# Smooth-quantised gated block, then top-2 LoRA mixture-of-experts feed-forward layer

A Trainium2 kernel in raw Bass, and a series of changes to it. Each change is traced through the code, then its result is given.

The kernel first runs two rounds of smoothed, rounded products per batch in the PSUM banks `A[0]` to `A[7]`, then computes routing, then walks expert tiles of 128 token pairs through `pX`, `pG`, `pU`, `pT` and `pY`. Each engine has its own block, and all order between engines comes from counted semaphores. Weights come in as chunks through the four-slot ring `raw`: the sync engine loads chunk n after `s_wlo` n - 3, the scalar engine's `split` writes the high part and raises `s_whi`, and the GPSIMD engine's `lo` writes the remainder and raises `s_wlo`. In the expert part the GPSIMD engine gathers rows, the tensor engine transposes and multiplies, and the scalar and vector engines evacuate PSUM, pipelined over tiles. At the end the two result rows of every token are loaded, weighted by `share` and added into `xs_all`, which is stored.

## The inputs

The reference program's inputs, by name, type and shape:

~~~text
x: float32 [4, 256, 256]
fside_BxS2xS2_0: float32 [4, 256, 256]
ctx_1024: float32 [4, 256, 128]
g_xattn: float32 [1]
g_ffn: float32 [1]
L0_ffn_expert_wealth: float32 [8]
L0_ffn_conf_W: float32 [8, 256]
L0_ffn_conf_b: float32 [8]
L0_ffn_base_gate: float32 [256, 896]
L0_ffn_base_up: float32 [256, 896]
L0_ffn_base_down: float32 [896, 256]
L0_ffn_gate_A: float32 [8, 256, 64]
L0_ffn_gate_B: float32 [8, 64, 896]
L0_ffn_up_A: float32 [8, 256, 64]
L0_ffn_up_B: float32 [8, 64, 896]
L0_ffn_down_A: float32 [8, 896, 64]
L0_ffn_down_B: float32 [8, 64, 256]
~~~

## The kernel

This version passes the check below. Parts that the changes do not touch are left out, as marked.

~~~python
from contextlib import ExitStack
import concourse.bass as bass
from concourse import mybir
ALU = mybir.AluOpType
ACT = mybir.ActivationFunctionType
F32 = mybir.dt.float32
F32R = mybir.dt.float32r
I32 = mybir.dt.int32
U32 = mybir.dt.uint32
BF16 = mybir.dt.bfloat16
AX_X = mybir.AxisListType.X
P = 128
EPS = 1e-6
LN_EPS = 1e-5
QMAX = 127.0
ROUND = 1.5 * 2.0 ** 23
BIG = 3.0e38
GE = 2
def pair_tiles(pairs, groups):
    return (pairs + groups * (P - 1)) // P
def products_of(m):
    def split_product(outs, hi, lo, whi, wlo, first, last):
        n = len(outs)
        for i in range(n):
            m.matmul(outs[i], hi, whi[i], start=first, stop=False, skip_group_check=True)
        for i in range(n):
            m.matmul(outs[i], hi, wlo[i], start=False, stop=False, skip_group_check=True)
        for i in range(n):
            ins = m.matmul(outs[i], lo, whi[i], start=False, stop=last, skip_group_check=True)
        return ins
    return split_product
def build(nc, x, fside, ctxw, g_xattn, g_ffn, wealth, conf_W, conf_b,
          base_gate, base_up, base_down, gate_A, gate_B, up_A, up_B, down_A, down_B, xn, gun, yg, out):
    NB, S, H = x.shape
    I2 = ctxw.shape[2]
    E, _, R = gate_A.shape
    I = base_gate.shape[1]
    ER = E * R
    SCALING = 16.0 / 64.0
    TB = S // P
    NT = NB * TB
    HC, EC, IC = H // P, ER // P, I // P
    IH = I // 2
    K = 2
    NG = K * NT
    PAIRS = NG * P
    G = E // GE
    GR = GE * R
    PT = pair_tiles(PAIRS, G)
# ... lines 50 to 53 left out
    with stack:
        def sem(name):
            return stack.enter_context(nc.semaphore(name))
        def sb(name, shape, dt=F32, scope=stack):
            return scope.enter_context(nc.sbuf_tensor(name, shape, dt))
        def ps(name, shape, dt=F32, scope=stack):
            return scope.enter_context(nc.psum_tensor(name, shape, dt))
# ... lines 61 to 69 left out
        WdB_hi = sb("WdB_hi", [P, G, H], F32R)
        WdB_lo = sb("WdB_lo", [P, G, H], F32R)
        RING, RW = 4, 512
        raw = sb("raw", [P, RING, RW])
        gid = sb("gid", [1, PT], I32)
        dest = sb("dest", [P, PT], I32)
        tok = sb("tok", [P, PT], I32)
        mask = sb("mask", [P, PT, GE])
        share = sb("share", [P, K, NT])
        gates = sb("gates", [P, 2])
        base_scope = ExitStack()
        Wbase_hi = sb("Wbase_hi", [P, 2, HC, I], F32R, base_scope)
        Wbase_lo = sb("Wbase_lo", [P, 2, HC, I], F32R, base_scope)
        part1 = ExitStack()
        with part1:
            def s1(name, shape, dt=F32):
                return sb(name, shape, dt, part1)
            ones = s1("ones", [P, P])
            bst = s1("bst", [P, NT, 6])
# ... lines 89 to 168 left out
            def s2(name, shape, dt=F32):
                return sb(name, shape, dt, part2)
# ... lines 171 to 194 left out
        with psum:
            A = [ps(f"bank{i}", [P, 512], F32, psum) for i in range(8)]
# ... lines 197 to 239 left out
        s_direct = sem("s_direct")
        s_xT, s_xhi, s_xlo = sem("s_xT"), sem("s_xhi"), sem("s_xlo")
        s_A, s_xac, s_xaT, s_xahi, s_xalo = sem("s_A"), sem("s_xac"), sem("s_xaT"), sem("s_xahi"), sem("s_xalo")
        s_g, s_u, s_silu, s_h = sem("s_g"), sem("s_u"), sem("s_silu"), sem("s_h")
        s_hT, s_hhi, s_hlo = sem("s_hT"), sem("s_hhi"), sem("s_hlo")
        s_Wd = sem("s_Wd")
        s_down, s_zc, s_zT, s_zhi, s_zlo, s_y, s_yc = (sem("s_downp"), sem("s_zc"), sem("s_zT"), sem("s_zhi"), sem("s_zlo"),
                                                       sem("s_y"), sem("s_yc"))
        d_rows = [sem(f"d_rows{b}") for b in range(NB)]
        s_out1, s_second, d_out = sem("s_out1"), sem("s_second"), sem("d_out")
        s_sum = [sem(f"s_sum{b}") for b in range(NB)]
        chunks = []
        def view(n):
            return raw[:, n % RING, :]
        def add(moves, hi, lo, width):
            chunks.append((moves, hi, lo, width))
        def add_rows(source, hi, lo):
            for i in range(2):
                cols = slice(i * IH, (i + 1) * IH)
                add([(view(len(chunks))[:, 0:IH], source[:, cols])], hi[:, cols], lo[:, cols], IH)
# ... lines 260 to 262 left out
        CH_BASE = len(chunks)
# ... lines 264 to 267 left out
        CH_A = len(chunks)
# ... lines 269 to 271 left out
        CH_B = len(chunks)
# ... lines 273 to 275 left out
        CH_DA = len(chunks)
# ... lines 277 to 285 left out
                Wd_hi[:, c0:c1, 0:H], Wd_lo[:, c0:c1, 0:H], w)
        NCH = len(chunks)
        landed = []
        for n in range(NCH):
            landed.append((landed[n - RING] if n >= RING else 0) + 16 * len(chunks[n][0]))
        PRE = NT - 2
        def results(b, k):
            g0 = (k * NT + TB * b) * P
            return yg[g0:g0 + TB * P, :].rearrange("(t p) h -> p t h", p=P)
        block = stack.enter_context(nc.Block())
        @block.sync
        def _(sp):
            xv = x.rearrange("b (j p) h -> p (b j) h", p=P)
            for b in range(NB):
                sp.dma_start(xs_all[:, 2 * b:2 * b + 2, :], xv[:, 2 * b:2 * b + 2, :]).then_inc(d_x[b], 16)
            for n, (moves, _, _, _) in enumerate(chunks):
                if n >= RING:
                    sp.wait_ge(s_wlo, n - RING + 1)
                for dst, src in moves:
                    sp.dma_start(dst, src).then_inc(d_raw[n % RING], 16)
            sp.wait_ge(d_y, 16 * PT)
            for b in range(NB):
                for k in range(K):
                    sp.dma_start(yr[:, k, TB * b:TB * (b + 1), :], results(b, k)).then_inc(d_rows[b], 16)
            ov = out.rearrange("b (j p) h -> b p j h", p=P)
            for b in range(NB):
                sp.wait_ge(s_sum[b], 1)
                sp.dma_start(ov[b], xs_all[:, TB * b:TB * (b + 1), :]).then_inc(d_out, 16)
            sp.wait_ge(d_out, 16 * NB)
        @block.gpsimd
        def _(pool):
            g = nc.gpsimd
            g.memset(ident[:, :], 0.0).then_inc(s_zero, 1)
            g.memset(ones[:, :], 1.0).then_inc(s_ones, 1)
            pool.wait_ge(s_zero, 1)
            g.affine_select(out=ident[:, :], in_=ident[:, :], compare_op=ALU.not_equal, fill=1.0, base=0,
                            pattern=[[-1, P]], channel_multiplier=1).then_inc(s_ident, 1)
            pool.wait_ge(s_ident, 1)
            g.tensor_copy(identb[:, :], ident[:, :]).then_inc(s_identb, 1)
            g.memset(before[:, :], 1.0).then_inc(s_before0, 1)
            pool.wait_ge(s_before0, 1)
            g.affine_select(out=before[:, :], in_=before[:, :], compare_op=ALU.is_ge, fill=0.0, base=-1,
                            pattern=[[1, P]], channel_multiplier=-1).then_inc(s_before, 1)
            pool.wait_ge(s_before, 1)
            g.tensor_copy(beforeb[:, :], before[:, :]).then_inc(s_before, 1)
            g.memset(onesb[:, :], 1.0).then_inc(s_onesb, 1)
# ... lines 332 to 338 left out
            def split_lo(n):
                _, hi, lo, width = chunks[n]
                src = raw[:, n % RING, 0:width]
                if n >= CH_1:
                    src = src.rearrange("p (c h) -> p c h", h=H)
                pool.wait_ge(s_whi, n + 1)
                g.tensor_tensor(lo, src, hi, ALU.subtract).then_inc(s_wlo, 1)
            lo_done = [0]
            def lo(count):
                for _ in range(count):
                    split_lo(lo_done[0])
                    lo_done[0] += 1
            def spread(n, factors):
                return (diag[:, 0:n, :], ident[:, :].unsqueeze(1).to_broadcast([P, n, P]), factors.unsqueeze(2).to_broadcast([P, n, P]),
                        ALU.mult)
            lo(4)
            pool.wait_ge(s_srs, 4)
            for b in range(NB):
                for w in range(2):
                    if b >= 1:
                        pool.wait_ge(s_bc, 2 * b - 1 + w)
                    g.tensor_tensor(diag[:, 2 * w:2 * w + 2, :], ident[:, :].unsqueeze(1).to_broadcast([P, HC, P]),
                                    s_rs[:, w, b, :].unsqueeze(2).to_broadcast([P, HC, P]), ALU.mult).then_inc(s_diag, 1)
            lo(4)
            for b in range(NB):
                pool.wait_ge(s_inv1, b + 1)
                if b == 0:
                    pool.wait_ge(s_bc, 2 * NB)
                else:
                    pool.wait_ge(s_wbc, b)
                g.tensor_tensor(*spread(2, sc1[:, b, 2:4])).then_inc(s_diagw, 1)
                lo(1 if b < 2 else 3)
            for b in range(NB):
                pool.wait_ge(s_sg, b + 1)
                g.tensor_tensor(q2[:, b, 0:2, :], hq[:, b % 2, :, 0:I2], hq[:, b % 2, :, I2:2 * I2], ALU.mult).then_inc(s_a, 1)
            pool.wait_ge(s_wbc, NB)
            pool.wait_ge(s_srs2, 1)
            for b in range(NB):
                if b >= 1:
                    pool.wait_ge(s_bc2, b)
                g.tensor_tensor(*spread(2, s_rs2[:, :, b])).then_inc(s_diag2, 1)
            lo(2)
            for b in range(NB):
                pool.wait_ge(s_inv2, b + 1)
                if b == 0:
                    pool.wait_ge(s_bc2, NB)
                else:
                    pool.wait_ge(s_cbc, b)
                g.tensor_tensor(*spread(2, sc2[:, b, 2:4])).then_inc(s_diagc, 1)
                lo(1)
            lo(CH_1 - lo_done[0])
            def gather(j):
                if j:
                    pool.wait_ge(s_xT, j)
                g.indirect_dma_start(out=xin[:, :], out_offset=None, in_=xn,
                                     in_offset=bass.IndirectOffsetOnAxis(ap=tok[:, j:j + 1], axis=0)).then_inc(d_xin, 16)
            def gather_base(j):
                if j >= 3:
                    pool.wait_ge(s_gadd, j - 1)
                    pool.wait_ge(s_uadd, j - 1)
                g.indirect_dma_start(out=bin_[:, j % 2].rearrange("p a i -> p (a i)"), out_offset=None, in_=gun,
                                     in_offset=bass.IndirectOffsetOnAxis(ap=tok[:, j:j + 1], axis=0)).then_inc(d_bin[j % 2], 16)
            def scatter(j):
                pool.wait_ge(s_yc, j + 1)
                g.indirect_dma_start(out=yg, out_offset=bass.IndirectOffsetOnAxis(ap=dest[:, j:j + 1], axis=0),
                                     in_=yb[:, :], in_offset=None).then_inc(d_y, 16)
            pool.wait_ge(s_plan, 1)
            pool.wait_ge(d_xn, 16 * NB)
            pool.wait_ge(s_share, 3)
            gather(0)
            gather(1)
            for i in range(2):
                pool.wait_ge(d_bn[i], 16 * NT // 2)
            pool.wait_ge(s_direct, 1)
            gather_base(1)
            gather_base(2)
            for n in range(CH_1, NCH):
                split_lo(n)
            for j in range(1, PT + 3):
                if 2 <= j < PT:
                    gather(j)
                if 3 <= j < PT:
                    gather_base(j)
                if j >= 3:
                    scatter(j - 3)
            for b in range(0, NB, 2):
                pool.wait_ge(s_out1, TB * (b + 1))
                pool.wait_ge(s_second, TB * (b + 1))
                bt = slice(TB * b, TB * (b + 1))
                g.tensor_tensor(xs_all[:, bt, :], xs_all[:, bt, :], yr[:, 1, bt, :], ALU.add).then_inc(s_sum[b], 1)
        @block.scalar
        def _(act):
            a = nc.scalar
            wv = fside.rearrange("b (j p) h -> p b j h", p=P)
            cv = ctxw.rearrange("b (j p) h -> p b j h", p=P)
            for b in range(NB):
                a.dma_start(q1[:, 2:4, b, :], wv[:, b]).then_inc(d_w[b], 16)
            for b in range(NB):
                a.dma_start(q2[:, b, 2:4, :], cv[:, b]).then_inc(d_c, 16)
            a.dma_start(cW[:, :], conf_W).then_inc(d_small, 16)
            a.dma_start(rows[:, 0, :], conf_b.rearrange("(a e) -> a e", a=1).to_broadcast([P, E])).then_inc(d_small, 16)
            a.dma_start(rows[:, 1, :], wealth.rearrange("(a e) -> a e", a=1).to_broadcast([P, E])).then_inc(d_small, 16)
            a.dma_start(gin[:, 0:1], g_xattn.rearrange("(a e) -> a e", a=1).to_broadcast([P, 1])).then_inc(d_small, 16)
            a.dma_start(gin[:, 1:2], g_ffn.rearrange("(a e) -> a e", a=1).to_broadcast([P, 1])).then_inc(d_small, 16)
            def split(count, end=CH_1):
                for _ in range(count):
                    if done[0] >= end:
                        break
                    n = done[0]
                    _, hi, _, width = chunks[n]
                    src = raw[:, n % RING, 0:width]
                    if n >= CH_1:
                        src = src.rearrange("p (c h) -> p c h", h=H)
                    act.wait_ge(d_raw[n % RING], landed[n])
                    a.copy(hi, src).then_inc(s_whi, 1)
                    done[0] += 1
# ... lines 455 to 461 left out
            def integers(b, clip, read, made, to, frm):
                act.wait_ge(clip, b + 1)
                if b >= 2:
                    act.wait_ge(read, b - 1)
                a.activation(to, frm, ACT.Identity, bias=rounder[:, 1:2]).then_inc(made, 1)
            def row_copy(b, made, used, copied):
                act.wait_ge(made, b + 1)
                if b >= 2:
                    act.wait_ge(used, b - 1)
                a.copy(wrow[:, b % 2, :], A[6 + b % 2][:, 0:S]).then_inc(copied, 1)
            act.wait_ge(s_rounder, 2)
            a.activation(warm[:, :], ones[:, 0:1], ACT.Silu).then_inc(s_warm, 1)
            for step in range(NB + 2):
                if step < NB:
                    for i in range(4):
                        act.wait_ge(s_inv1, step + 1)
                        a.activation(q1[:, i, step, :], q1[:, i, step, :], ACT.Identity, scale=inv1[:, step, i:i + 1],
                                     bias=rounder[:, 0:1]).then_inc(s_scaled, 1)
                b = step - 1
                if 0 <= b < NB:
                    integers(b, s_clip, s_q1Tp, s_q1i, q1i[:, b % 2], q1[:, :, b, :])
                    split(1)
                b = step - 2
                if 0 <= b < NB:
                    row_copy(b, s_wbc, s_deq1, s_wrow)
                    split(1)
            for b in range(NB):
                act.wait_ge(s_deq1, b + 1)
                a.activation(hq[:, b % 2, :, 0:I2], hq[:, b % 2, :, 0:I2], ACT.Silu).then_inc(s_sg, 1)
            act.wait_ge(d_small, 80)
            a.activation(gates[:, :], gin[:, :], ACT.Tanh).then_inc(s_gate, 1)
            split(2)
            act.wait_ge(s_ratio2, 1)
            a.activation(s_rs2[:, 1], tmp4[:, :], ACT.Sqrt).then_inc(s_sq2, 1)
            for step in range(NB + 2):
                if step < NB:
                    for i in range(4):
                        act.wait_ge(s_inv2, step + 1)
                        a.activation(q2[:, step, i, :], q2[:, step, i, :], ACT.Identity, scale=inv2[:, step, i:i + 1],
                                     bias=rounder[:, 0:1]).then_inc(s_scaled2, 1)
                b = step - 1
# ... lines 503 to 513 left out
            def x2_hi(b):
                act.wait_ge(s_x2Tp, b + 1)
                a.dma_start(xn[b * S:(b + 1) * S, :].rearrange("(t p) h -> p t h", p=P), q1[:, 0:2, b, :]).then_inc(d_xn, 16)
                a.copy(x2T_hi[:, b].rearrange("p c s -> p (c s)"), X2[b][:, :]).then_inc(s_x2hi, 1)
            act.wait_ge(s_q2i, NB)
            for b in range(NB):
# ... lines 520 to 523 left out
                split(2)
            def base_out(t):
                for gu, (made, copied, pp) in enumerate(((s_bg, s_bgc, pG), (s_bu, s_buc, pU))):
                    act.wait_ge(made, t + 1)
                    if t >= 2 and gu == 0:
                        act.wait_ge(d_bn[t % 2], 16 * (t // 2))
                    elif t == 0 and gu == 0:
                        act.wait_ge(s_x1, NB)
                    a.copy(brow[:, t % 2, gu].rearrange("p (a i) -> p a i", a=2), pp[:, :, 0:IH]).then_inc(copied, 1)
                act.wait_ge(s_bgc, t + 1)
                act.wait_ge(s_buc, t + 1)
                a.dma_start(gun[t * P:(t + 1) * P, :], brow[:, t % 2].rearrange("p a i -> p (a i)")).then_inc(d_bn[t % 2], 16)
# ... lines 536 to 546 left out
            act.wait_ge(s_dif, 1)
            a.activation(share[:, 0, :], dif[:, :], ACT.Sigmoid).then_inc(s_share, 1)
            a.activation(share[:, 1, :], dif[:, :], ACT.Sigmoid, scale=-1.0).then_inc(s_share, 1)
            for t in range(3, PRE):
# ... lines 551 to 555 left out
            act.wait_ge(s_share, 3)
            def x_hi(j):
                act.wait_ge(s_xT, j + 1)
                if not (isinstance(j, int) and j == 0):
                    act.wait_ge(s_A, j)
                if isinstance(j, int) and j == 1:
                    act.wait_ge(s_direct, 1)
                a.copy(xT_hi[:, :, :].rearrange("p c q -> p (c q)"), pX[:, 0:H]).then_inc(s_xhi, 1)
            def xa_hi(j, first=False):
                act.wait_ge(s_xaT, j + 1)
                if not first:
                    act.wait_ge(s_u, j)
                a.copy(xaT_hi[:, :, :].rearrange("p a q -> p (a q)"), pX[:, H:H + 2 * P]).then_inc(s_xahi, 1)
            def group(j):
                src = gid[0:1, j:j + 1] if isinstance(j, int) else gid[0:1, bass.ds(j, 1)]
                return act.value_load(src, min_val=0, max_val=G - 1)
            def down_A_group(j, i, g):
                if isinstance(j, int) and j == 0:
                    act.wait_ge(s_wlo, CH_DA)
                else:
                    act.wait_ge(s_down, j)
                to, w = ((Wd_hi, WdA_hi), (Wd_lo, WdA_lo))[i]
                a.copy(to[:, :, H:H + GR], w[:, :, bass.ds(g, 1), :].rearrange("p c a r -> p c (a r)")).then_inc(s_Wd, 1)
            def silu(j):
                act.wait_ge(s_gadd, j + 1)
                a.activation(gb[:, :], gb[:, :], ACT.Silu).then_inc(s_silu, 1)
            def h_hi(j, first=False):
                act.wait_ge(s_hT, j + 1)
# ... lines 584 to 587 left out
            def z_hi(j, first=False):
                act.wait_ge(s_zT, j + 1)
                if not first:
                    act.wait_ge(s_y, j)
                a.copy(zT_hi[:, :], pX[:, 0:P]).then_inc(s_zhi, 1)
            def tile(j, back=True, back2=True, back3=True, last=False):
                if back:
                    g = group(j - 1)
                    h_hi(j - 1, not back2)
                if back2:
                    z_hi(j - 2, not back3)
                if back:
                    down_A_group(j - 1, 0, g)
                    down_A_group(j - 1, 1, g)
                if not last:
                    x_hi(j + 1)
                silu(j)
                if not last:
                    xa_hi(j + 1)
            x_hi(0)
            base_out(PRE)
            xa_hi(0, first=True)
            for t in range(PRE + 1, NT):
                base_out(t)
            for i in range(2):
                act.wait_ge(d_bn[i], 16 * NT // 2)
            split(NCH - CH_1, NCH)
            tile(0, back=False, back2=False)
            tile(1, back2=False)
            tile(2, back3=False)
            with act.Fori(3, PT - 1) as j:
                tile(j)
            tile(PT - 1, last=True)
            g = group(PT - 1)
            h_hi(PT - 1)
            z_hi(PT - 2)
            down_A_group(PT - 1, 0, g)
            down_A_group(PT - 1, 1, g)
            z_hi(PT - 1)
            for t in range(NT):
                act.wait_ge(d_rows[t // TB], 16 * K)
                a.activation(yr[:, 1, t, :], yr[:, 1, t, :], ACT.Copy, scale=share[:, 1, t:t + 1]).then_inc(s_second, 1)
        @block.vector
        def _(dve):
            v = nc.vector
            chains = [0]
            s_chain = sem("s_chain")
            def link(ins):
                ins.then_inc(s_chain, 1)
                chains[0] += 1
                dve.wait_ge(s_chain, chains[0])
            for t in range(NT):
                dve.wait_ge(d_x[t // TB], 16)
                v.bn_stats(bst[:, t, :], xs_all[:, t, :]).then_inc(s_stat, 1)
            for t in range(NT):
                dve.wait_ge(s_stat, t + 1)
                ins = v.bn_aggr(mv[:, t, :], bst[:, t, :])
            link(ins)
            v.tensor_scalar(mv[:, :, 1], mv[:, :, 1], LN_EPS, None, ALU.add).then_inc(s_var, 1)
            for b in range(NB):
                dve.wait_ge(s_wT, b + 1)
                v.tensor_reduce(amx[:, 1, b, :], A[4 + b][:, :].rearrange("p (c s) -> p c s", c=HC), AX_X, ALU.max,
                                apply_absolute_value=True).then_inc(s_wamax, 1)
            dve.wait_ge(s_std, 1)
            v.reciprocal(rstd[:, :], rstd[:, :]).then_inc(s_rstd, 1)
# ... lines 653 to 656 left out
            for b in range(NB):
                dve.wait_ge(s_xT1, b + 1)
                v.tensor_reduce(amx[:, 0, b, :], A[b][:, :].rearrange("p (c s) -> p c s", c=HC), AX_X, ALU.max,
                                apply_absolute_value=True).then_inc(s_xamax, 1)
            dve.wait_ge(s_xamax, NB)
            dve.wait_ge(s_wamax, NB)
# ... lines 663 to 667 left out
            for b in range(NB):
                dve.wait_ge(s_cT, b // 2 + 1)
                v.tensor_reduce(amx2[:, 1, b:b + 1], A[6 + b // 2][:, (b % 2) * S:(b % 2 + 1) * S], AX_X, ALU.max,
                                apply_absolute_value=True).then_inc(s_camax, 1)
            dve.wait_ge(s_sq, 1)
            v.tensor_scalar(s_rs[:, 1], s_rs[:, 1], EPS, None, ALU.max).then_inc(s_srs, 1)
            dve.wait_ge(s_srs, 3)
            v.reciprocal(s_rs[:, 0], s_rs[:, 1]).then_inc(s_srs, 1)
            dve.wait_ge(s_srs, 4)
            def smooth(b):
                dve.wait_ge(s_bc, 2 * b + 2)
                dve.wait_ge(s_xn, NT)
                dve.wait_ge(d_w[b], 16)
                for w in range(2):
                    qv = q1[:, 2 * w:2 * w + 2, b, :]
                    v.tensor_tensor(qv, qv, A[b][:, w * H:(w + 1) * H].unsqueeze(1).to_broadcast([P, 2, H]), ALU.mult).then_inc(s_smooth, 1)
                dve.wait_ge(s_smooth, 2 * b + 2)
                v.tensor_reduce(am1[:, b, :], q1[:, :, b, :], AX_X, ALU.max, apply_absolute_value=True).then_inc(s_am1, 1)
                dve.wait_ge(s_am1, b + 1)
                scales(am1[:, b, :], inv1[:, b, :], sc1[:, b, :], s_inv1, b)
            def scales(am, inv, sc, s_inv, b):
                link(v.tensor_scalar(am, am, EPS, None, ALU.max))
                v.tensor_scalar(sc, am, 1.0 / QMAX, None, ALU.mult)
                link(v.reciprocal(inv, am))
                v.tensor_scalar(inv, inv, QMAX, None, ALU.mult).then_inc(s_inv, 1)
            def clip1(b):
                dve.wait_ge(s_scaled, 4 * b + 4)
                qf = q1[:, :, b, :]
                v.tensor_scalar(qf, qf, ROUND + QMAX, ROUND - QMAX, ALU.min, ALU.max).then_inc(s_clip, 1)
# ... lines 697 to 742 left out
            def clip2(b):
                dve.wait_ge(s_scaled2, 4 * b + 4)
                qf = q2[:, b].rearrange("p i h -> p (i h)")
                v.tensor_scalar(qf, qf, ROUND + QMAX, ROUND - QMAX, ALU.min, ALU.max).then_inc(s_clip2, 1)
# ... lines 747 to 753 left out
            def x2_lo(b):
                dve.wait_ge(s_x2hi, b + 1)
                v.tensor_tensor(x2T_lo[:, b].rearrange("p c s -> p (c s)"), X2[b][:, :],
                                x2T_hi[:, b].rearrange("p c s -> p (c s)"), ALU.subtract).then_inc(s_x2lo, 1)
# ... lines 758 to 793 left out
            def row(r):
                return rows[:, r, :].unsqueeze(1).to_broadcast([P, NT, E])
            def per_tile(ap):
                return ap.unsqueeze(2).to_broadcast([P, NT, E])
# ... lines 798 to 825 left out
            CNT = NG * G
            def floor_of(out_, in_, plus):
                link(v.tensor_scalar(out_, in_, 1.0 / P, plus - 0.5 + 0.5 / P, ALU.mult, ALU.add))
                link(v.tensor_scalar(out_, out_, ROUND, ROUND, ALU.add, ALU.subtract))
# ... lines 830 to 871 left out
            def x_lo(j):
                dve.wait_ge(s_xhi, j + 1)
                v.tensor_tensor(xT_lo[:, :, :].rearrange("p c q -> p (c q)"), pX[:, 0:H],
                                xT_hi[:, :, :].rearrange("p c q -> p (c q)"), ALU.subtract).then_inc(s_xlo, 1)
# ... lines 876 to 880 left out
            def xa_mask(j, first=False):
                dve.wait_ge(s_A, j + 1)
                if not first:
                    dve.wait_ge(s_xaT, j)
                v.tensor_tensor(xa[:, :, :, :], pX[:, H:2 * H].rearrange("p (a e r) -> p a e r", a=2, e=GE), mask_of(j, 2),
                                ALU.mult).then_inc(s_xac, 1)
# ... lines 887 to 892 left out
            def xa_lo(j):
                dve.wait_ge(s_xahi, j + 1)
                v.tensor_tensor(xaT_lo[:, :, :].rearrange("p a q -> p (a q)"), pX[:, H:H + 2 * P],
                                xaT_hi[:, :, :].rearrange("p a q -> p (a q)"), ALU.subtract).then_inc(s_xalo, 1)
            def halves(ap):
                return ap.rearrange("p (a i) -> p a i", a=2)
            def g_add(j, slot, first=False):
                dve.wait_ge(s_g, j + 1)
                if first:
                    v.tensor_copy(halves(gb[:, :]), pG[:, :, 0:IH]).then_inc(s_gadd, 1)
                    return
                dve.wait_ge(d_bin[slot], 8 * j + (0, 8)[slot])
                dve.wait_ge(s_h, j)
                v.tensor_tensor(halves(gb[:, :]), pG[:, :, 0:IH], halves(bin_[:, slot, 0, :]), ALU.add).then_inc(s_gadd, 1)
            def u_add(j, slot, first=False):
                dve.wait_ge(s_u, j + 1)
                if first:
                    v.tensor_copy(halves(hbuf[:, :]), pU[:, :, 0:IH]).then_inc(s_uadd, 1)
                    return
                dve.wait_ge(s_hT, j)
                v.tensor_tensor(halves(hbuf[:, :]), pU[:, :, 0:IH], halves(bin_[:, slot, 1, :]), ALU.add).then_inc(s_uadd, 1)
            def h_mul(j):
                dve.wait_ge(s_silu, j + 1)
                dve.wait_ge(s_uadd, j + 1)
                v.tensor_tensor(hbuf[:, :], hbuf[:, :], gb[:, :], ALU.mult).then_inc(s_h, 1)
# ... lines 918 to 922 left out
            def z_lo(j):
                dve.wait_ge(s_zhi, j + 1)
                v.tensor_tensor(zT_lo[:, :], pX[:, 0:P], zT_hi[:, :], ALU.subtract).then_inc(s_zlo, 1)
            def y_copy(j, first=False):
                dve.wait_ge(s_y, j + 1)
                if not first:
                    dve.wait_ge(d_y, 16 * j)
                v.tensor_copy(yb[:, :], pY[:, 0:H]).then_inc(s_yc, 1)
            def tile(j, slot, back=True, back2=True, back3=True, last=False):
                if back2:
                    z_lo(j - 2)
                if back:
                    h_lo(j - 1)
                if back2:
                    y_copy(j - 2, not back3)
                g_add(j, slot, not back)
                if not last:
                    x_lo(j + 1)
                u_add(j, slot, not back)
                h_mul(j)
                if not last:
                    xa_mask(j + 1)
                    xa_lo(j + 1)
                if back:
                    z_mask(j - 1, not back2)
            x_lo(0)
            xa_mask(0, True)
            xa_lo(0)
            for i in range(2):
                dve.wait_ge(d_bn[i], 16 * NT // 2)
            tile(0, 0, back=False, back2=False)
            tile(1, 1, back2=False)
            tile(2, 0, back3=False)
            tile(3, 1)
            with dve.Fori(4, PT - 2, 2) as j:
                tile(j, 0)
                tile(j + 1, 1)
            tile(PT - 1, (PT - 1) % 2, last=True)
            z_lo(PT - 2)
            h_lo(PT - 1)
            y_copy(PT - 2)
            z_mask(PT - 1)
            z_lo(PT - 1)
            y_copy(PT - 1)
            for b in range(NB):
                dve.wait_ge(d_rows[b], 16 * K)
                for t in range(TB * b, TB * (b + 1)):
                    v.scalar_tensor_tensor(out=xs_all[:, t, :], in0=yr[:, 0, t, :], scalar=share[:, 0, t:t + 1],
                                           in1=xs_all[:, t, :], op0=ALU.mult, op1=ALU.add).then_inc(s_out1, 1)
                if b % 2:
                    dve.wait_ge(s_out1, TB * (b + 1))
                    dve.wait_ge(s_second, TB * (b + 1))
                    bt = slice(TB * b, TB * (b + 1))
                    v.tensor_tensor(xs_all[:, bt, :], xs_all[:, bt, :], yr[:, 1, bt, :], ALU.add).then_inc(s_sum[b], 1)
        @block.tensor
        def _(pe):
            m = nc.tensor
            pe.wait_ge(s_ident, 1)
            pe.wait_ge(s_identb, 1)
            pe.wait_ge(s_ones, 1)
            for b in range(NB):
                pe.wait_ge(d_w[b], 16)
                for c in range(HC):
# ... lines 986 to 996 left out
                pe.wait_ge(s_wamax, NB)
                for j in range(TB):
                    ins = m.transpose(A[6 + b // 2][:, (b % 2) * S + j * P:(b % 2) * S + (j + 1) * P], q2[:, b, 2 + j, :], ident[:, :])
                if b % 2:
                    ins.then_inc(s_cT, 1)
            pe.wait_ge(s_xamax, NB)
            for b in range(NB):
                for w in range(2):
                    pe.wait_ge(s_diag, 2 * b + w + 1)
                    m.matmul(A[b][:, w * H:(w + 1) * H], ones[:, :], diag[:, 2 * w:2 * w + 2, :].rearrange("p a q -> p (a q)"),
                             start=True, stop=True).then_inc(s_bc, 1)
            pe.wait_ge(s_camax, NB)
            def products1(b):
                pe.wait_ge(s_q1T, b + 1)
                if b >= 2:
                    pe.wait_ge(s_deq1, b - 1)
                for j in range(TB):
                    for c in range(HC):
                        ins = m.matmul(A[4 + b % 2][:, j * S:(j + 1) * S], q1T[:, b % 2, 0, c, j * P:(j + 1) * P],
                                       q1T[:, b % 2, 1, c, :], start=(c == 0), stop=(c == HC - 1))
                ins.then_inc(s_mm1, 1)
            for b in range(NB):
# ... lines 1019 to 1030 left out
                if b >= 2:
                    pe.wait_ge(s_wrow, b - 1)
                m.matmul(A[6 + b % 2][:, 0:S], ones[:, :], diag[:, 0:2, :].rearrange("p a q -> p (a q)"), start=True, stop=True).then_inc(s_wbc, 1)
            products1(NB - 1)
            pe.wait_ge(s_wrow, NB)
# ... lines 1036 to 1041 left out
            for b in range(NB):
                pe.wait_ge(s_diag2, b + 1)
                m.matmul(A[b][:, 0:2 * I2], ones[:, :], diag[:, 0:2, :].rearrange("p a q -> p (a q)"), start=True, stop=True).then_inc(s_bc2, 1)
            def products2(b):
                pe.wait_ge(s_q2T, b + 1)
# ... lines 1047 to 1091 left out
            def base_product(gu, c, x_hi, x_lo, last):
                pp = (pG, pU)[gu]
                return split_product([pp[:, i, 0:IH] for i in range(2)], x_hi, x_lo,
                                     [Wbase_hi[:, gu, c, i * IH:(i + 1) * IH] for i in range(2)],
                                     [Wbase_lo[:, gu, c, i * IH:(i + 1) * IH] for i in range(2)], c == 0, last)
            def base(t):
                b, q = t // TB, slice((t % TB) * P, (t % TB + 1) * P)
                for gu, (made, copied) in enumerate(((s_bg, s_bgc), (s_bu, s_buc))):
                    if t >= 1:
                        pe.wait_ge(copied, t)
                    for c in range(HC):
                        if t == 0:
                            pe.wait_ge(s_wlo, 2 * (gu * HC + c + 1))
                        ins = base_product(gu, c, x2T_hi[:, b, c, q], x2T_lo[:, b, c, q], c == HC - 1)
                    ins.then_inc(made, 1)
# ... lines 1107 to 1124 left out
            CNT = NG * G
# ... lines 1126 to 1143 left out
            def group(j):
                src = gid[0:1, j:j + 1] if isinstance(j, int) else gid[0:1, bass.ds(j, 1)]
                return pe.value_load(src, min_val=0, max_val=G - 1)
            def x_T(j, first=False):
                pe.wait_ge(d_xin, 16 * (j + 1))
                for c in range(HC):
                    ins = m.transpose(pX[:, c * P:(c + 1) * P], xin[:, c * P:(c + 1) * P], ident[:, :])
                ins.then_inc(s_xT, 1)
            def project_A(j, e, first=False):
                pe.wait_ge(s_xlo, j + 1)
                for c in range(HC):
                    wsl = [w[:, c, :, bass.ds(e, 1), :].rearrange("p a g r -> p a (g r)") for w in (WA_hi, WA_lo)]
                    ins = split_product([pX[:, H:2 * H].rearrange("p (a r) -> p a r", a=2)], xT_hi[:, c, :], xT_lo[:, c, :],
                                        [wsl[0]], [wsl[1]], c == 0, c == HC - 1)
                ins.then_inc(s_A, 1)
            def xa_T(j):
                pe.wait_ge(s_xac, j + 1)
                for gu in range(2):
                    ins = m.transpose(pX[:, H + gu * P:H + (gu + 1) * P], xa[:, gu].rearrange("p e r -> p (e r)"), ident[:, :])
                ins.then_inc(s_xaT, 1)
            def expand_B(j, gu, halves_, e, first=False):
                if halves_[0] == 0:
                    if gu == 0:
                        pe.wait_ge(s_xalo, j + 1)
                    if first:
                        pe.wait_ge(s_wlo, CH_B)
                    else:
                        pe.wait_ge((s_gadd, s_uadd)[gu], j)
                pp = (pG, pU)[gu]
                for i in halves_:
                    wsl = [w[:, gu, bass.ds(e, 1), i * IH:(i + 1) * IH].rearrange("p a w -> p (a w)") for w in (WB_hi, WB_lo)]
                    ins = split_product([pp[:, i, 0:IH]], xaT_hi[:, gu, :], xaT_lo[:, gu, :], [wsl[0]], [wsl[1]], not first, True)
                if i == 1:
                    ins.then_inc((s_g, s_u)[gu], 1)
            def h_T(j, first=False):
                pe.wait_ge(s_h, j + 1)
                if not first:
                    pe.wait_ge(s_hlo, j)
                for c in range(IC):
                    ins = m.transpose(pT[:, c // 4, (c % 4) * P:(c % 4 + 1) * P], hbuf[:, c * P:(c + 1) * P], ident[:, :])
                ins.then_inc(s_hT, 1)
            def down_products(j, chunks_, first=False):
                if chunks_[0] == 0:
                    pe.wait_ge(s_hlo, j + 1)
                    pe.wait_ge(s_Wd, 2 * (j + 1))
                    if first:
                        pe.wait_ge(s_wlo, NCH)
                    else:
                        pe.wait_ge(s_yc, j)
                        pe.wait_ge(s_zc, j)
                for c in chunks_:
                    ins = split_product([pY[:, 0:H + GR]], hT_hi[:, c, :], hT_lo[:, c, :],
                                        [Wd_hi[:, c, :]], [Wd_lo[:, c, :]], c == 0, c == IC - 1)
                if c == IC - 1:
                    ins.then_inc(s_down, 1)
            def z_T(j):
                pe.wait_ge(s_zc, j + 1)
                m.transpose(pX[:, 0:P], zb[:, :, :].rearrange("p e r -> p (e r)"), ident[:, :]).then_inc(s_zT, 1)
            def down_B_products(j, e):
                pe.wait_ge(s_zlo, j + 1)
                wsl = [w[:, bass.ds(e, 1), :].rearrange("p a w -> p (a w)") for w in (WdB_hi, WdB_lo)]
                split_product([pY[:, 0:H]], zT_hi[:, :], zT_lo[:, :], [wsl[0]], [wsl[1]], False, True).then_inc(s_y, 1)
            def tile(j, back=True, back2=True, last=False):
                e = group(j)
                expand_B(j, 0, (0,), e, not back)
                if back2:
                    z_T(j - 2)
                expand_B(j, 0, (1,), e, not back)
                expand_B(j, 1, (0,), e, not back)
                if back2:
                    down_B_products(j - 2, group(j - 2))
                expand_B(j, 1, (1,), e, not back)
                if not last:
                    x_T(j + 1)
                if back:
                    down_products(j - 1, range(0, 3), not back2)
                if not last:
                    project_A(j + 1, group(j + 1))
                if back:
                    down_products(j - 1, range(3, IC - 1), not back2)
                if not last:
                    xa_T(j + 1)
                if back:
                    down_products(j - 1, range(IC - 1, IC), not back2)
                h_T(j, not back)
            x_T(0)
            base(PRE)
            pe.wait_ge(s_wlo, CH_A)
            project_A(0, group(0))
            base(PRE + 1)
            xa_T(0)
            for gu, copied in enumerate((s_bgc, s_buc)):
                pe.wait_ge(copied, NT)
                for c in range(HC):
                    ins = base_product(gu, c, xT_hi[:, c, :], xT_lo[:, c, :], False)
            ins.then_inc(s_direct, 1)
            tile(0, back=False, back2=False)
            tile(1, back2=False)
            tile(2)
            tile(3)
            with pe.Fori(4, PT - 2, 2) as j:
                tile(j)
                tile(j + 1)
            tile(PT - 1, last=True)
            z_T(PT - 2)
            down_B_products(PT - 2, group(PT - 2))
# ... lines 1250 to 1252 left out
_INS = ['x', 'fside_BxS2xS2_0', 'ctx_1024', 'g_xattn', 'g_ffn', 'L0_ffn_expert_wealth', 'L0_ffn_conf_W', 'L0_ffn_conf_b',
        'L0_ffn_base_gate', 'L0_ffn_base_up', 'L0_ffn_base_down', 'L0_ffn_gate_A', 'L0_ffn_gate_B', 'L0_ffn_up_A',
        'L0_ffn_up_B', 'L0_ffn_down_A', 'L0_ffn_down_B']
def kernel(**inputs):
# ... lines 1257 to 1262 left out
    for name in _INS:
        a = _np.ascontiguousarray(inputs[name])
        arrays[f"in_{name}_dram"] = a
        args.append(nc.dram_tensor(f"in_{name}_dram", a.shape, _mybir.dt.from_np(a.dtype), kind="ExternalInput").ap())
# ... lines 1267 to 1269 left out
    for name, rows, cols in (("normed", tokens, shape[2]), ("base_products", tokens, 2 * inputs['L0_ffn_base_gate'].shape[1]),
                             ("results", pairs + 128 * tiles, shape[2])):
        args.append(nc.dram_tensor(name, [rows, cols], _mybir.dt.float32, kind="Internal").ap())
    args.append(nc.dram_tensor("out_0_dram", shape, _mybir.dt.from_np(_np.dtype('float32')), kind="ExternalOutput").ap())
# ... lines 1274 to 1277 left out
~~~

## The check

Each version is built for the chip and then run in the instruction-level simulator with its race detector on. The run must end, and the outputs must be finite and agree with the reference within bounds. A version can fail by a data race (a PSUM bank conflict among them), a semaphore race, a deadlock, NaN or inf, wrong values, a read of memory that it has not written, or a refusal by the build. The simulator fills memory that was never written with NaN and refuses most reads of bytes that still belong to an earlier tile.

## Change 1, to the kernel above

~~~diff
--- before.py
+++ after.py
@@ -246,8 +246,7 @@
         s_down, s_zc, s_zT, s_zhi, s_zlo, s_y, s_yc = (sem("s_downp"), sem("s_zc"), sem("s_zT"), sem("s_zhi"), sem("s_zlo"),
                                                        sem("s_y"), sem("s_yc"))
         d_rows = [sem(f"d_rows{b}") for b in range(NB)]
-        s_out1, s_second, d_out = sem("s_out1"), sem("s_second"), sem("d_out")
-        s_sum = [sem(f"s_sum{b}") for b in range(NB)]
+        s_out1, s_outr, d_out = sem("s_out1"), sem("s_outr"), sem("d_out")
         chunks = []
         def view(n):
             return raw[:, n % RING, :]
@@ -309,7 +308,7 @@
                     sp.dma_start(yr[:, k, TB * b:TB * (b + 1), :], results(b, k)).then_inc(d_rows[b], 16)
             ov = out.rearrange("b (j p) h -> b p j h", p=P)
             for b in range(NB):
-                sp.wait_ge(s_sum[b], 1)
+                sp.wait_ge(s_outr, TB * (b + 1))
                 sp.dma_start(ov[b], xs_all[:, TB * b:TB * (b + 1), :]).then_inc(d_out, 16)
             sp.wait_ge(d_out, 16 * NB)
         @block.gpsimd
@@ -367,7 +366,7 @@
                 else:
                     pool.wait_ge(s_wbc, b)
                 g.tensor_tensor(*spread(2, sc1[:, b, 2:4])).then_inc(s_diagw, 1)
-                lo(1 if b < 2 else 3)
+                lo(2)
             for b in range(NB):
                 pool.wait_ge(s_sg, b + 1)
                 g.tensor_tensor(q2[:, b, 0:2, :], hq[:, b % 2, :, 0:I2], hq[:, b % 2, :, I2:2 * I2], ALU.mult).then_inc(s_a, 1)
@@ -421,11 +420,6 @@
                     gather_base(j)
                 if j >= 3:
                     scatter(j - 3)
-            for b in range(0, NB, 2):
-                pool.wait_ge(s_out1, TB * (b + 1))
-                pool.wait_ge(s_second, TB * (b + 1))
-                bt = slice(TB * b, TB * (b + 1))
-                g.tensor_tensor(xs_all[:, bt, :], xs_all[:, bt, :], yr[:, 1, bt, :], ALU.add).then_inc(s_sum[b], 1)
         @block.scalar
         def _(act):
             a = nc.scalar
@@ -624,9 +618,6 @@
             down_A_group(PT - 1, 0, g)
             down_A_group(PT - 1, 1, g)
             z_hi(PT - 1)
-            for t in range(NT):
-                act.wait_ge(d_rows[t // TB], 16 * K)
-                a.activation(yr[:, 1, t, :], yr[:, 1, t, :], ACT.Copy, scale=share[:, 1, t:t + 1]).then_inc(s_second, 1)
         @block.vector
         def _(dve):
             v = nc.vector
@@ -679,6 +670,7 @@
                 dve.wait_ge(s_xn, NT)
                 dve.wait_ge(d_w[b], 16)
                 for w in range(2):
+                    dve.wait_ge(s_bc, 2 * b + 1 + w)
                     qv = q1[:, 2 * w:2 * w + 2, b, :]
                     v.tensor_tensor(qv, qv, A[b][:, w * H:(w + 1) * H].unsqueeze(1).to_broadcast([P, 2, H]), ALU.mult).then_inc(s_smooth, 1)
                 dve.wait_ge(s_smooth, 2 * b + 2)
@@ -966,14 +958,12 @@
             y_copy(PT - 1)
             for b in range(NB):
                 dve.wait_ge(d_rows[b], 16 * K)
-                for t in range(TB * b, TB * (b + 1)):
-                    v.scalar_tensor_tensor(out=xs_all[:, t, :], in0=yr[:, 0, t, :], scalar=share[:, 0, t:t + 1],
-                                           in1=xs_all[:, t, :], op0=ALU.mult, op1=ALU.add).then_inc(s_out1, 1)
-                if b % 2:
-                    dve.wait_ge(s_out1, TB * (b + 1))
-                    dve.wait_ge(s_second, TB * (b + 1))
-                    bt = slice(TB * b, TB * (b + 1))
-                    v.tensor_tensor(xs_all[:, bt, :], xs_all[:, bt, :], yr[:, 1, bt, :], ALU.add).then_inc(s_sum[b], 1)
+                for k, done in enumerate((s_out1, s_outr)):
+                    for t in range(TB * b, TB * (b + 1)):
+                        if k:
+                            dve.wait_ge(s_out1, t + 1)
+                        v.scalar_tensor_tensor(out=xs_all[:, t, :], in0=yr[:, k, t, :], scalar=share[:, k, t:t + 1],
+                                               in1=xs_all[:, t, :], op0=ALU.mult, op1=ALU.add).then_inc(done, 1)
         @block.tensor
         def _(pe):
             m = nc.tensor
~~~

This change moves the final weighted sum wholly to the vector engine as two `scalar_tensor_tensor` passes counted by `s_out1` and `s_outr`, evens the `lo` counts, and adds an `s_bc` wait in `smooth`. Two things are to be checked: whether `s_outr` reaches each output DMA's threshold only after both terms are in `xs_all`, and whether each `lo(2)` has its `s_whi` counts without a cyclic wait.

For each batch the vector engine issues two sums with k = 0, then two with k = 1. The k = 1 sum of tile t waits for `s_out1` t + 1, and the queue is a strict FIFO, so tile t already holds its first term. Only k = 1 sums raise `s_outr`; the thresholds 2, 4, 6 and 8 of `sp.wait_ge(s_outr, TB * (b + 1))` therefore cover both terms. The added `s_bc` wait never exceeds the `2 * b + 2` already awaited.

Eight `lo` precede the loop, so `lo(2)` behind `diagw` product b needs `s_whi` 10 + 2b. In the kernel above, which ends without a race, the first `q2` product stands behind `lo` 16 and reads `hq[:, 0]` before the batch 2 Silu overwrites it. The scalar loop's eight splits thus reach 16, and at least eight precede them.

Ahead of `row_copy` 0, 1 and 2 stand at least 10, 12 and 14 splits, and the sixteenth follows `row_copy` 3. From the GPSIMD engine each copy needs only `diagw` products issued before that `lo(2)`, and the `integers` calls ahead wait for `s_clip` and for `s_q1Tp` of a batch two earlier. Chunk 9 + 2b needs `s_wlo` 6 + 2b, and 8 + 2b are issued. No circle forms.

Verdict: it passes the check.

Result: the version passed the check.

## Change 2, on top of change 1

~~~diff
--- before.py
+++ after.py
@@ -291,6 +291,8 @@
         def results(b, k):
             g0 = (k * NT + TB * b) * P
             return yg[g0:g0 + TB * P, :].rearrange("(t p) h -> p t h", p=P)
+        def factors_bank(b, w):
+            return A[4] if b == 0 and w == 1 else A[b]
         block = stack.enter_context(nc.Block())
         @block.sync
         def _(sp):
@@ -666,13 +668,12 @@
             v.reciprocal(s_rs[:, 0], s_rs[:, 1]).then_inc(s_srs, 1)
             dve.wait_ge(s_srs, 4)
             def smooth(b):
-                dve.wait_ge(s_bc, 2 * b + 2)
                 dve.wait_ge(s_xn, NT)
                 dve.wait_ge(d_w[b], 16)
                 for w in range(2):
-                    dve.wait_ge(s_bc, 2 * b + 1 + w)
+                    dve.wait_ge(s_bc, 2 * b + 1 + w if b == 0 else 2 * b + 2)
                     qv = q1[:, 2 * w:2 * w + 2, b, :]
-                    v.tensor_tensor(qv, qv, A[b][:, w * H:(w + 1) * H].unsqueeze(1).to_broadcast([P, 2, H]), ALU.mult).then_inc(s_smooth, 1)
+                    v.tensor_tensor(qv, qv, factors_bank(b, w)[:, w * H:(w + 1) * H].unsqueeze(1).to_broadcast([P, 2, H]), ALU.mult).then_inc(s_smooth, 1)
                 dve.wait_ge(s_smooth, 2 * b + 2)
                 v.tensor_reduce(am1[:, b, :], q1[:, :, b, :], AX_X, ALU.max, apply_absolute_value=True).then_inc(s_am1, 1)
                 dve.wait_ge(s_am1, b + 1)
@@ -993,7 +994,7 @@
             for b in range(NB):
                 for w in range(2):
                     pe.wait_ge(s_diag, 2 * b + w + 1)
-                    m.matmul(A[b][:, w * H:(w + 1) * H], ones[:, :], diag[:, 2 * w:2 * w + 2, :].rearrange("p a q -> p (a q)"),
+                    m.matmul(factors_bank(b, w)[:, w * H:(w + 1) * H], ones[:, :], diag[:, 2 * w:2 * w + 2, :].rearrange("p a q -> p (a q)"),
                              start=True, stop=True).then_inc(s_bc, 1)
             pe.wait_ge(s_camax, NB)
             def products1(b):
~~~

This change puts the second factors product of batch 0 into `A[4]` through `factors_bank`, and lets the first half of `smooth(0)` start after one `s_bc` increment. Two things are to be checked: whether `A[4]` is free from its earlier readers until `smooth(0)` has read it, and whether the matmul that may run beside the first half's read of `A[0]` writes a different bank.

`A[4]` is read earlier by the vector engine's reduction into `amx[:, 1, 0, :]`, which raises `s_wamax`. The tensor engine passes `pe.wait_ge(s_wamax, NB)` before its factors loop, so that read is over when the matmul for b = 0, w = 1 writes `A[4][:, 256:512]`. `smooth(0)` reads the same slice through `factors_bank` after `s_bc` 2. The next printed writer of `A[4]` is `products1(0)`, which waits for `s_q1T` 1. Its operand comes from integers that need `s_clip`, `s_scaled` and `s_inv1` of batch 0, and `s_inv1` is raised only behind `dve.wait_ge(s_smooth, 2 * b + 2)`. So `A[4]` is free over the whole span.

Each `A[i]` holds 512 fp32 per partition, 2048 bytes, one bank. After `s_bc` 1 the matmul into `A[0]` is complete, since matmuls complete in program order. While the first half reads `A[0]`, the tensor engine can run the matmuls into `A[4]` and `A[1]` to `A[3]`, which are other banks. For b of 1 and more both halves wait for `2 * b + 2`, when both matmuls into `A[b]` are complete.

Verdict: it passes the check.

Result: the version passed the check.

## Change 3, to the kernel above

~~~diff
--- before.py
+++ after.py
@@ -292,6 +292,8 @@
         def results(b, k):
             g0 = (k * NT + TB * b) * P
             return yg[g0:g0 + TB * P, :].rearrange("(t p) h -> p t h", p=P)
+        def factors_bank(b, w):
+            return A[4] if b == 0 and w == 1 else A[b]
         block = stack.enter_context(nc.Block())
         @block.sync
         def _(sp):
@@ -367,10 +369,11 @@
                 else:
                     pool.wait_ge(s_wbc, b)
                 g.tensor_tensor(*spread(2, sc1[:, b, 2:4])).then_inc(s_diagw, 1)
-                lo(1 if b < 2 else 3)
+                lo((1, 1, 2, 2)[b])
             for b in range(NB):
                 pool.wait_ge(s_sg, b + 1)
                 g.tensor_tensor(q2[:, b, 0:2, :], hq[:, b % 2, :, 0:I2], hq[:, b % 2, :, I2:2 * I2], ALU.mult).then_inc(s_a, 1)
+            lo(2)
             pool.wait_ge(s_wbc, NB)
             pool.wait_ge(s_srs2, 1)
             for b in range(NB):
@@ -484,13 +487,14 @@
                 b = step - 2
                 if 0 <= b < NB:
                     row_copy(b, s_wbc, s_deq1, s_wrow)
-                    split(1)
+                    if b < 3:
+                        split(1)
             for b in range(NB):
                 act.wait_ge(s_deq1, b + 1)
                 a.activation(hq[:, b % 2, :, 0:I2], hq[:, b % 2, :, 0:I2], ACT.Silu).then_inc(s_sg, 1)
             act.wait_ge(d_small, 80)
             a.activation(gates[:, :], gin[:, :], ACT.Tanh).then_inc(s_gate, 1)
-            split(2)
+            split(3)
             act.wait_ge(s_ratio2, 1)
             a.activation(s_rs2[:, 1], tmp4[:, :], ACT.Sqrt).then_inc(s_sq2, 1)
             for step in range(NB + 2):
@@ -675,12 +679,12 @@
             v.reciprocal(s_rs[:, 0], s_rs[:, 1]).then_inc(s_srs, 1)
             dve.wait_ge(s_srs, 4)
             def smooth(b):
-                dve.wait_ge(s_bc, 2 * b + 2)
                 dve.wait_ge(s_xn, NT)
                 dve.wait_ge(d_w[b], 16)
                 for w in range(2):
+                    dve.wait_ge(s_bc, 2 * b + 1 + w if b == 0 else 2 * b + 2)
                     qv = q1[:, 2 * w:2 * w + 2, b, :]
-                    v.tensor_tensor(qv, qv, A[b][:, w * H:(w + 1) * H].unsqueeze(1).to_broadcast([P, 2, H]), ALU.mult).then_inc(s_smooth, 1)
+                    v.tensor_tensor(qv, qv, factors_bank(b, w)[:, w * H:(w + 1) * H].unsqueeze(1).to_broadcast([P, 2, H]), ALU.mult).then_inc(s_smooth, 1)
                 dve.wait_ge(s_smooth, 2 * b + 2)
                 v.tensor_reduce(am1[:, b, :], q1[:, :, b, :], AX_X, ALU.max, apply_absolute_value=True).then_inc(s_am1, 1)
                 dve.wait_ge(s_am1, b + 1)
@@ -1003,7 +1007,7 @@
             for b in range(NB):
                 for w in range(2):
                     pe.wait_ge(s_diag, 2 * b + w + 1)
-                    m.matmul(A[b][:, w * H:(w + 1) * H], ones[:, :], diag[:, 2 * w:2 * w + 2, :].rearrange("p a q -> p (a q)"),
+                    m.matmul(factors_bank(b, w)[:, w * H:(w + 1) * H], ones[:, :], diag[:, 2 * w:2 * w + 2, :].rearrange("p a q -> p (a q)"),
                              start=True, stop=True).then_inc(s_bc, 1)
             pe.wait_ge(s_camax, NB)
             def products1(b):
~~~

This change places one batch 0 factors product in `A[4]` for both writer and reader, relaxes the first `s_bc` wait in `smooth`, and moves some `lo` and `split` calls later. Two things are to be checked: whether `A[4]` holds those factors undisturbed from the matmul until `smooth(0)` reads them, and whether the moved `lo` and `split` calls satisfy their `s_whi` and `d_raw` waits without a cycle.

The earlier reader of `A[4]`, the reduction into `amx[:, 1, 0, :]`, is closed by `pe.wait_ge(s_wamax, NB)` ahead of the factors loop. The matmul for b = 0, w = 1 writes `A[4][:, 256:512]`, and `smooth(0)` reads that slice after `s_bc` 2; its first half reads `A[0]` after `s_bc` 1, and no later factors matmul writes `A[0]`. `products1(0)` writes `A[4]` next, from integers scaled after `s_inv1` 1, so the factors stand undisturbed.

Behind the `diagw` products `lo` now reaches 9, 10, 12 and 14. In the kernel above, which ends without a race, the first `q2` product stands behind `lo` 16 and precedes the batch 2 Silu on `hq[:, 0]`, so eight loop splits reach 16 there. Seven reach at least 15, enough for 14.

There `split(2)` ends with at most 16 `lo` issued, because the next stand behind `s_srs2`, which needs the Sqrt after that split. As 7 + 3 = 8 + 2, `split(3)` ends on the same chunk. So at most ten splits precede the loop, and its seventh needs at most `s_wlo` 13, behind `diagw` product 3, whose `s_wbc` 3 and `s_inv1` 4 the scalar engine has awaited by then. The three chunks of `split(3)` need `s_wlo` of at most 14, 15 and 16. The first supplies `s_whi` 16, which the moved `lo(2)` needs, and no circle forms.

Verdict: it passes the check.

Result: the version passed the check.

## Change 4, on top of change 3

~~~diff
--- before.py
+++ after.py
@@ -76,6 +76,7 @@
         tok = sb("tok", [P, PT], I32)
         mask = sb("mask", [P, PT, GE])
         share = sb("share", [P, K, NT])
+        warm2 = sb("warm2", [P, 1])
         gates = sb("gates", [P, 2])
         base_scope = ExitStack()
         Wbase_hi = sb("Wbase_hi", [P, 2, HC, I], F32R, base_scope)
@@ -609,14 +610,16 @@
                 if not last:
                     xa_hi(j + 1)
             x_hi(0)
-            base_out(PRE)
+            for t in range(PRE, NT):
+                base_out(t)
             xa_hi(0, first=True)
-            for t in range(PRE + 1, NT):
-                base_out(t)
+            a.activation(warm2[:, :], gates[:, 0:1], ACT.Silu).then_inc(s_warm, 1)
+            x_hi(1)
             for i in range(2):
                 act.wait_ge(d_bn[i], 16 * NT // 2)
             split(NCH - CH_1, NCH)
-            tile(0, back=False, back2=False)
+            silu(0)
+            xa_hi(1)
             tile(1, back2=False)
             tile(2, back3=False)
             with act.Fori(3, PT - 1) as j:
@@ -952,9 +955,14 @@
             x_lo(0)
             xa_mask(0, True)
             xa_lo(0)
+            x_lo(1)
             for i in range(2):
                 dve.wait_ge(d_bn[i], 16 * NT // 2)
-            tile(0, 0, back=False, back2=False)
+            g_add(0, 0, True)
+            xa_mask(1)
+            u_add(0, 0, True)
+            xa_lo(1)
+            h_mul(0)
             tile(1, 1, back2=False)
             tile(2, 0, back3=False)
             tile(3, 1)
@@ -1207,29 +1215,26 @@
                 pe.wait_ge(s_zlo, j + 1)
                 wsl = [w[:, bass.ds(e, 1), :].rearrange("p a w -> p (a w)") for w in (WdB_hi, WdB_lo)]
                 split_product([pY[:, 0:H]], zT_hi[:, :], zT_lo[:, :], [wsl[0]], [wsl[1]], False, True).then_inc(s_y, 1)
-            def tile(j, back=True, back2=True, last=False):
+            def tile(j, back2=True, last=False):
                 e = group(j)
-                expand_B(j, 0, (0,), e, not back)
+                expand_B(j, 0, (0,), e)
                 if back2:
                     z_T(j - 2)
-                expand_B(j, 0, (1,), e, not back)
-                expand_B(j, 1, (0,), e, not back)
+                expand_B(j, 0, (1,), e)
+                expand_B(j, 1, (0,), e)
                 if back2:
                     down_B_products(j - 2, group(j - 2))
-                expand_B(j, 1, (1,), e, not back)
+                expand_B(j, 1, (1,), e)
                 if not last:
                     x_T(j + 1)
-                if back:
-                    down_products(j - 1, range(0, 3), not back2)
+                down_products(j - 1, range(0, 3), not back2)
                 if not last:
                     project_A(j + 1, group(j + 1))
-                if back:
-                    down_products(j - 1, range(3, IC - 1), not back2)
+                down_products(j - 1, range(3, IC - 1), not back2)
                 if not last:
                     xa_T(j + 1)
-                if back:
-                    down_products(j - 1, range(IC - 1, IC), not back2)
-                h_T(j, not back)
+                down_products(j - 1, range(IC - 1, IC), not back2)
+                h_T(j)
             x_T(0)
             base(PRE)
             pe.wait_ge(s_wlo, CH_A)
@@ -1241,7 +1246,14 @@
                 for c in range(HC):
                     ins = base_product(gu, c, xT_hi[:, c, :], xT_lo[:, c, :], False)
             ins.then_inc(s_direct, 1)
-            tile(0, back=False, back2=False)
+            pe.wait_ge(s_xalo, 1)
+            x_T(1)
+            e = group(0)
+            expand_B(0, 0, (0, 1), e, True)
+            project_A(1, group(1))
+            expand_B(0, 1, (0, 1), e, True)
+            xa_T(1)
+            h_T(0, True)
             tile(1, back2=False)
             tile(2)
             tile(3)
~~~

This change unrolls tile 0 on the scalar, vector and tensor engines so that tile 1's transpose and projection overlap it, and adds a `warm2` activation. Two things are to be checked: whether `x_T(1)`, `project_A(1)` and `xa_T(1)` write `pX` only after tile 0's reads of it, and whether the new orders of `silu(0)`, `xa_hi(1)`, `xa_lo(1)`, `h_mul(0)` and `h_T(0, True)` contain no cyclic wait.

`xa_hi(0)` and then `xa_lo(0)` are the last reads of `pX` in tile 0's projection. `xa_lo(0)` raises `s_xalo` to 1, and `pe.wait_ge(s_xalo, 1)` stands directly before `x_T(1)`. `project_A(1)` waits for `s_xlo` 2, raised by `x_lo(1)` after `x_hi(1)`, so both reads of columns 0 to 255 are over. `xa_T(1)` waits for `s_xac` 2, behind the read in `xa_mask(1)`. `expand_B(0, ...)` writes `pG` and `pU` only, so every reuse of `pX` is ordered.

`base_out(NT - 1)` now precedes `xa_hi(0)`, and the tensor engine issues `base(PRE + 1)` before `xa_T(0)`, so it is served. `x_T(1)` leads to `x_hi(1)` and `x_lo(1)`. `expand_B(0, 0, ...)` gives `s_g` 1, then `g_add(0)`, then `silu(0)`. `project_A(1)` gives `s_A` 2 to `xa_mask(1)`.

`expand_B(0, 1, ...)` runs with `first` set, has no `s_uadd` wait and gives `s_u` 1 to `u_add(0)`. `xa_T(1)` then serves `xa_hi(1)`, that serves `xa_lo(1)`, and `h_mul(0)` finds `s_silu` 1 and `s_uadd` 1 and releases `h_T(0, True)`. Each wait looks back along this chain, so it ends.

Verdict: it passes the check.

Result: the version passed the check.

## Change 5, on top of change 4

~~~diff
--- before.py
+++ after.py
@@ -961,8 +961,8 @@
             g_add(0, 0, True)
             xa_mask(1)
             u_add(0, 0, True)
+            h_mul(0)
             xa_lo(1)
-            h_mul(0)
             tile(1, 1, back2=False)
             tile(2, 0, back3=False)
             tile(3, 1)
@@ -1225,6 +1225,8 @@
                 if back2:
                     down_B_products(j - 2, group(j - 2))
                 expand_B(j, 1, (1,), e)
+                if not back2:
+                    h_T(0, True)
                 if not last:
                     x_T(j + 1)
                 down_products(j - 1, range(0, 3), not back2)
@@ -1245,15 +1247,14 @@
                 pe.wait_ge(copied, NT)
                 for c in range(HC):
                     ins = base_product(gu, c, xT_hi[:, c, :], xT_lo[:, c, :], False)
+                if gu == 0:
+                    x_T(1)
             ins.then_inc(s_direct, 1)
-            pe.wait_ge(s_xalo, 1)
-            x_T(1)
             e = group(0)
             expand_B(0, 0, (0, 1), e, True)
             project_A(1, group(1))
             expand_B(0, 1, (0, 1), e, True)
             xa_T(1)
-            h_T(0, True)
             tile(1, back2=False)
             tile(2)
             tile(3)
~~~

This change issues `x_T(1)` between the two direct base products, drops the explicit `s_xalo` wait, moves `h_T(0, True)` into tile 1, and puts `h_mul(0)` before `xa_lo(1)`. Two things are to be checked: whether `x_T(1)` writes `pX` without conflicting with `xa_hi(0)` and `xa_lo(0)`, and whether the later `h_T(0, True)` still supplies `s_hT` to its waiters without a cycle.

Between `xa_T(0)` and the new `x_T(1)` the tensor engine waits only for `s_bgc` NT and `d_xin` 32. `s_bgc` NT comes from `base_out(NT - 1)`, which the scalar engine issues before `xa_hi(0)`, and `gather(1)` itself waits only for `s_xT` 1. `xa_hi(0)` waits for `s_xaT` 1, raised by `xa_T(0)`, and copies `pX[:, H:H + 2 * P]`. So `x_T(1)` can write `pX` columns 0 to 255 while the scalar engine reads columns 256 to 511 of that bank. `xa_lo(0)` reads there too, and the `s_xalo` wait in `expand_B(0, 0, ...)` comes only after the transposes. The skill's PSUM page says that two engines on one bank and quadrant collide even on disjoint columns.

`h_T(0, True)` now follows `expand_B(1, 1, (1,), e)`, which stands behind waits for `s_xalo` 2, `s_gadd` 1 and `s_uadd` 1. `silu(0)` precedes `xa_hi(1)`, and `h_mul(0)` precedes `xa_lo(1)`, so `s_h` 1 is there. The waiters for `s_hT` 1, `h_hi(0)` and `u_add(1, 1)`, come later in their queues, so no circle forms there.

The unordered write and read of `pX` are a race.

Verdict: it fails with a data race.

Result: the version failed with a data race.

~~~text
PsumBankConflict: PSUM bank conflict (core 0): Activation READ(pX) and the earlier PE WRITE(pX) both use PSUM bank 7, partitions 0-31, and nothing orders them: the earlier instruction is PE instruction #454 and engine Activation is only synchronized with PE instructions through #440. Two engines may not access one 2048-byte PSUM bank within the same 32-partition quadrant at the same time, reads included and whether or not their bytes overlap (here partitions 0-127 on PE and 0-127 on Activation): the bank is one single-ported RAM per partition and the hardware does not arbitrate. On trn2 the NEFF runs to completion and NRT reports TRAINIUM_NC_ERROR_TYPE_PSUM_COLLISION (NRT_EXEC_COMPLETED_WITH_ERR, code 1004), a colliding read can return corrupted data and a colliding Activation or DVE write is mostly dropped; measured for every pairing of a PE write, an Activation read or write and a DVE read or write in one block, clean across quadrants and across banks. Order the two with a semaphore wait, or put them on different banks. (neuron-cc's scheduler fences such pairs, in a pass concourse does not run; Tile serializes the accesses to each PSUM bank.)
[cut]
~~~
